# Separate completion semaphores for the projection-weight loads in the fused cross-attention and MoE kernel

A Trainium2 kernel in raw Bass, reviewed for correctness before it was run.

## The reference

~~~python
import numpy as np
import jax
import jax.numpy as jnp
def _softmax(x, axis=-1):
    return jax.nn.softmax(x, axis=axis)
def _gelu(x):
    return jax.nn.gelu(x, approximate=True)
def _silu(x):
    return jax.nn.silu(x)
def _sigmoid(x):
    return jax.nn.sigmoid(x)
def _layernorm(x, axis=-1, eps=1e-05):
    m = jnp.mean(x, axis=axis, keepdims=True)
    v = jnp.var(x, axis=axis, keepdims=True)
    return (x - m) / jnp.sqrt(v + eps)
def _scatter_add(tgt, idx, src, axis=0):
    return tgt.at[idx].add(src)
def _segment_sum(src, seg, n):
    return jax.ops.segment_sum(src, seg, n)
kernel_name = 'mk_xattn_ffn_d1_seqx_r4_4ec89c'
def setup_inputs(seed: int=0):
    np.random.seed(seed)
    _w = jnp.asarray
    def _rec_inputs():
        import jax
        import jax.numpy as jnp
        _rk = jax.random.key(seed)
        x = 7.22e-05 + 1 * jax.random.normal(jax.random.fold_in(_rk, 1), (16, 128, 256), jnp.float32)
        _lenS = 128 - jax.random.randint(jax.random.fold_in(_rk, 7), (16,), 0, max(1, 128 // 4) + 1, jnp.int32)
        _lenS2 = 128 - jax.random.randint(jax.random.fold_in(_rk, 8), (16,), 0, max(1, 128 // 4) + 1, jnp.int32)
        _ctx_1024P = jax.random.normal(jax.random.fold_in(_rk, 11), (16, 16, 256), jnp.float32)
        _ctx_1024c = jax.random.dirichlet(jax.random.fold_in(_rk, 511), 0.3 * jnp.ones((16,), jnp.float32), (16, 128))
        _ctx_1024t = jnp.einsum('bsk,bkd->bsd', _ctx_1024c, _ctx_1024P)
        _ctx_1024t = _ctx_1024t * jax.lax.rsqrt(jnp.mean(jnp.square(_ctx_1024t)) + 1e-12) * 0.953939
        ctx_1024 = 0.00191187 + 0.999416 * (_ctx_1024t + 0.3 * jax.random.normal(jax.random.fold_in(_rk, 611), (16, 128, 256), jnp.float32))
        return (x, ctx_1024)
    x, ctx_1024 = _rec_inputs()
    def _L0_xattn_setup():
        import jax, jax.numpy as jnp
        import numpy as np
        EPS = 1e-06
        def _rmsnorm(x, w, eps=EPS):
            x32 = x.astype(jnp.float32)
            var = jnp.mean(x32 * x32, axis=-1, keepdims=True)
            return (x32 * jax.lax.rsqrt(var + eps)).astype(x.dtype) * w
        key = jax.random.key(seed)
        ks = jax.random.split(key, 6)
        B, S, K, H = (4, 512, 64, 256)
        return {'hidden_states': jax.random.normal(ks[0], (B, S, H), jnp.float32), 'memory_state': jax.random.normal(ks[1], (B, K, H), jnp.float32), 'q_w': jax.random.normal(ks[2], (H, H), jnp.float32) * (1.0 / np.sqrt(H)), 'k_w': jax.random.normal(ks[3], (H, H), jnp.float32) * (1.0 / np.sqrt(H)), 'norm_w': jnp.ones((H,), jnp.float32), 'gate_w': jax.random.normal(ks[4], (H, H), jnp.float32) * 0.02, 'gate_b': jnp.zeros((H,), jnp.float32)}
    _L0_xattn_all = _L0_xattn_setup()
    _L0_xattn_in = {k: v for k, v in _L0_xattn_all.items() if k in ('q_w', 'k_w', 'norm_w', 'gate_w', 'gate_b')}
    del _L0_xattn_all
    def _L0_ffn_setup():
        import jax, jax.numpy as jnp
        import numpy as np
        S, B, D, E, C, FF = (512, 4, 256, 8, 512, 1024)
        N = S * B
        key = jax.random.key(seed)
        ks = jax.random.split(key, 7)
        return {'hidden_states': jax.random.normal(ks[0], (S, B, D), dtype=jnp.float32), 'combine_weights': jax.random.uniform(ks[1], (N, E), dtype=jnp.float32), 'top_idx': jax.random.randint(ks[2], (C, E), 0, N, dtype=jnp.int64), 'W1': jax.random.normal(ks[3], (E, D, FF), dtype=jnp.float32) * (1.0 / np.sqrt(D)), 'b1': jnp.zeros((E, FF), dtype=jnp.float32), 'W2': jax.random.normal(ks[4], (E, FF, D), dtype=jnp.float32) * (1.0 / np.sqrt(FF)), 'b2': jnp.zeros((E, D), dtype=jnp.float32)}
    _L0_ffn_all = _L0_ffn_setup()
    _L0_ffn_in = {k: v for k, v in _L0_ffn_all.items() if k in ('combine_weights', 'top_idx', 'W1', 'b1', 'W2', 'b2')}
    del _L0_ffn_all
    return {'x': x, 'ctx_1024': ctx_1024, 'L0_xattn_q_w': _L0_xattn_in['q_w'], 'L0_xattn_k_w': _L0_xattn_in['k_w'], 'L0_xattn_norm_w': _L0_xattn_in['norm_w'], 'L0_xattn_gate_w': _L0_xattn_in['gate_w'], 'L0_xattn_gate_b': _L0_xattn_in['gate_b'], 'L0_ffn_combine_weights': _L0_ffn_in['combine_weights'], 'L0_ffn_top_idx': _L0_ffn_in['top_idx'], 'L0_ffn_W1': _L0_ffn_in['W1'], 'L0_ffn_b1': _L0_ffn_in['b1'], 'L0_ffn_W2': _L0_ffn_in['W2'], 'L0_ffn_b2': _L0_ffn_in['b2']}
def reference(x, ctx_1024, L0_xattn_q_w, L0_xattn_k_w, L0_xattn_norm_w, L0_xattn_gate_w, L0_xattn_gate_b, L0_ffn_combine_weights, L0_ffn_top_idx, L0_ffn_W1, L0_ffn_b1, L0_ffn_W2, L0_ffn_b2):
    import jax
    import jax.numpy as jnp
    def _L0_xattn_ref(hidden_states, memory_state, q_w, k_w, norm_w, gate_w, gate_b):
        import jax, jax.numpy as jnp
        import numpy as np
        EPS = 1e-06
        def _rmsnorm(x, w, eps=EPS):
            x32 = x.astype(jnp.float32)
            var = jnp.mean(x32 * x32, axis=-1, keepdims=True)
            return (x32 * jax.lax.rsqrt(var + eps)).astype(x.dtype) * w
        B, S, H = hidden_states.shape
        K = memory_state.shape[1]
        scale = 1.0 / np.sqrt(H)
        normed = _rmsnorm(hidden_states, norm_w)
        v_pool = jnp.concatenate([normed, memory_state], axis=1)
        q = jnp.einsum('bsh,oh->bso', normed, q_w)
        k = jnp.einsum('bth,oh->bto', v_pool, k_w)
        logits = jnp.einsum('bsd,btd->bst', q, k) * scale
        local = jnp.tril(jnp.ones((S, S), bool))
        mask = jnp.concatenate([local, jnp.ones((S, K), bool)], axis=1)
        logits = jnp.where(mask[None], logits, -jnp.inf)
        attn = jax.nn.softmax(logits, axis=-1)
        h_tilde = jnp.einsum('bst,bth->bsh', attn, v_pool)
        alpha = jax.nn.sigmoid(jnp.einsum('bsh,oh->bso', hidden_states, gate_w) + gate_b)
        return (1.0 - alpha) * hidden_states + alpha * h_tilde
    def _L0_ffn_ref(hidden_states, combine_weights, top_idx, W1, b1, W2, b2):
        import jax, jax.numpy as jnp
        import numpy as np
        S, B, D, E, C, FF = (512, 4, 256, 8, 512, 1024)
        N = S * B
        s, b, d = hidden_states.shape
        x = hidden_states.reshape(-1, d)
        tok = top_idx.T
        gathered = x[tok]
        h = jax.nn.gelu(jnp.einsum('ecd,edf->ecf', gathered, W1) + b1[:, None, :])
        out_e = jnp.einsum('ecf,efd->ecd', h, W2) + b2[:, None, :]
        e_ids = jnp.arange(tok.shape[0])[:, None]
        w = combine_weights[tok, e_ids]
        weighted = (out_e * w[..., None]).reshape(-1, d)
        out = jnp.zeros_like(x).at[tok.reshape(-1)].add(weighted)
        return out.reshape(s, b, d)
    x = x + _L0_xattn_ref(_layernorm(x, axis=-1), ctx_1024, L0_xattn_q_w, L0_xattn_k_w, L0_xattn_norm_w, L0_xattn_gate_w, L0_xattn_gate_b)
    x = x + _L0_ffn_ref(_layernorm(x, axis=-1), L0_ffn_combine_weights, L0_ffn_top_idx, L0_ffn_W1, L0_ffn_b1, L0_ffn_W2, L0_ffn_b2)
    return x
_drawn_inputs = setup_inputs
def setup_inputs(seed=0):
    import zlib
    import numpy as np
    out = dict(_drawn_inputs(seed))
    spreads = {'L0_xattn_norm_w': (1.0, 0.6),
     'L0_xattn_gate_b': (0.0, 0.47),
     'L0_ffn_b1': (0.0, 0.1),
     'L0_ffn_b2': (0.0, 0.1)}
    factors = {}
    for name, (base, spread) in spreads.items():
        noise = np.random.default_rng([zlib.crc32(name.encode()), seed]).standard_normal(out[name].shape)
        drawn = base * np.exp(spread * noise) if base else spread * noise
        out[name] = jnp.asarray(drawn.astype(out[name].dtype))
    for name, factor in factors.items():
        out[name] = (out[name] * factor).astype(out[name].dtype)
    return out
~~~

## The kernel before

This version failed with a semaphore race:

~~~text
SemaphoreRace: PE (I-1822) waits for semaphore $106 wts_loaded >= 32, which can be met by SP (I-53) (incremented it to 16), SP (I-54) (incremented it to 32) and also by SP (I-54) (incremented it to 32), SP (I-60) (incremented it to 48): on hardware the wait may pass after either.
~~~

~~~python
import concourse.bass as bass
from concourse import mybir
from contextlib import ExitStack
def build_xattn_moe(nc, x_in, ctx_in, q_w, k_w, norm_w, gate_w, gate_b, comb_w, top_idx, W1, b1, W2, b2, out):
    F32, F32R, BF16, I32, U32 = (mybir.dt.float32, mybir.dt.float32r, mybir.dt.bfloat16,
                                 mybir.dt.int32, mybir.dt.uint32)
    ALU, ACT = mybir.AluOpType, mybir.ActivationFunctionType
    ds = bass.ds
    P = 128
    NB, S, H = x_in.shape
    N = NB * S
    KH = H // P
    NPAIR = NB // 2
    SCALE = float(H) ** -0.5
    C, NE = top_idx.shape
    FF = W1.shape[2]
    NF = FF // P
    NT = C // P
    ROW = H + NE
    LN_EPS, RMS_EPS = 1e-5, 1e-6
    PIECE = 512
    W1C = KH * FF
    WC = W1C + NF * H
    NCH = 4
    CH = WC // NCH
    DUP = 1024.0
    SKIP = 4096.0
    MASKED = -1e30
    ctx = ExitStack()
    with ctx:
        def sb(name, shape, dt=F32):
            return ctx.enter_context(nc.sbuf_tensor(name, shape, dt))
        def sem(name):
            return ctx.enter_context(nc.semaphore(name))
        rows_dram = nc.dram_tensor("token_rows", [N, ROW], F32, kind="Internal").ap()
        ident = sb("ident", [P, P])
        causal = sb("causal", [P, 2 * S])
        norm_w_bc = sb("norm_w_bc", [P, 2 * H])
        norm_wT = sb("norm_wT", [P, KH])
        gate_b_bc = sb("gate_b_bc", [P, H])
        Mqk = sb("Mqk", [P, KH, H])
        gateT = sb("gateT", [P, KH, H])
        bias_rows = sb("bias_rows", [NE * NF, P])
        biasT = sb("biasT", [P, NE * NF])
        wts = sb("wts", [P, 3, KH, H])
        x_all = sb("x_all", [P, NB * H])
        idx_all = sb("idx_all", [P, NT, NE], I32)
        idx_f = sb("idx_f", [P, NT * NE])
        idx_rows = sb("idx_rows", [P, C * NE], I32)
        x3 = x_all[:, :].rearrange("p (b h) -> p b h", h=H)
        bn6 = sb("bn6", [P, NB, 6])
        mv = sb("mv", [P, NB, 2])
        pow_in = sb("pow_in", [P, 2, NB])
        pow_out = sb("pow_out", [P, 2, NB])
        half_neg = sb("half_neg", [P, 2, NB])
        rms_t = sb("rms_t", [P, NB])
        rms = sb("rms", [P, NB])
        h = sb("h", [P, 2, 2, H])
        hn_cnat = sb("hn_cnat", [P, 2, 2 * 2 * H])
        normed = sb("normed", [P, 2, 2, H])
        hn = hn_cnat[:, 0, :].rearrange("p (s b h) -> p s b h", s=2, b=2)
        cnat = hn_cnat[:, 1, :].rearrange("p (s b h) -> p s b h", s=2, b=2)
        keysT = sb("keysT", [P, 2, KH, 2 * S])
        hnT = sb("hnT", [P, 2, KH, 2 * S])
        qT = sb("qT", [P, KH, 2 * S])
        probs = sb("probs", [P, 2, 2 * S])
        probsT = sb("probsT", [P, 2, 2, S])
        gate_t = sb("gate_t", [P, 2 * H])
        diff = sb("diff", [P, 2, H])
        x_plus_h = sb("x_plus_h", [P, 2, 2 * H])
        x2 = sb("x2", [P, 2, 2, H])
        xn2 = sb("xn2", [P, 2, 2, H])
        mx = sb("mx", [P, 2])
        neg_mx = sb("neg_mx", [P, 2])
        rsum = sb("rsum", [P, 2])
        rinv = sb("rinv", [P, 2])
        bn6b = sb("bn6b", [P, 2, 6])
        mv2 = sb("mv2", [P, 2, 2, 2])
        var_eps = sb("var_eps", [P, 2, 2])
        rstd2 = sb("rstd2", [P, 2, 2])
        shift2 = sb("shift2", [P, 2, 2])
        w_raw = sb("w_raw", [P, WC])
        w_hi = sb("w_hi", [P, 2, WC], F32R)
        w_lo = sb("w_lo", [P, 2, WC], F32R)
        x_hi = sb("x_hi", [P, 2, KH, C], F32R)
        x_lo = sb("x_lo", [P, 2, KH, C], F32R)
        g_hi = sb("g_hi", [P, 2, C], F32R)
        g_lo = sb("g_lo", [P, 2, C], F32R)
        seen = sb("seen", [P, NT, C], BF16)
        junk = sb("junk", [P, C], BF16)
        total = sb("total", [P, NT])
        factor = sb("factor", [P, NT])
        skip_f = sb("skip_f", [P, NT])
        gidx = sb("gidx", [P, 2, NT], I32)
        sidx = sb("sidx", [P, NT], I32)
        xg = x_all[:, 0:2 * NT * ROW].rearrange("p (s t r) -> p s t r", s=2, t=NT)
        accg = x_all[:, 2 * NT * ROW:2 * NT * ROW + NT * H].rearrange("p (t h) -> p t h", h=H)
        b2_bc = hn_cnat[:, :, :].rearrange("p a c -> p (a c)")
        g32 = keysT[:, :, :, :].rearrange("p f k c -> p f (k c)")
        newrow = h[:, :, :, :].rearrange("p s b h -> p (s b) h")
        banks = [ctx.enter_context(nc.psum_tensor(f"bank{i}", [P, 512], F32)) for i in range(8)]
        ps_hnT = banks[0][:, :].rearrange("p (k b t) -> p k b t", k=KH, b=2)
        ps_cT = banks[1][:, :].rearrange("p (k b t) -> p k b t", k=KH, b=2)
        ps_q = banks[2][:, :].rearrange("p (k t) -> p k t", k=KH)
        ps_log = [banks[3][:, 0:2 * S], banks[4][:, 0:2 * S]]
        ps_gate = banks[5][:, :].rearrange("p (b t) -> p b t", b=2)
        ps_pT = banks[6][:, :].rearrange("p (b j s) -> p b j s", b=2, j=2)
        ps_pv = banks[7][:, :].rearrange("p (b t) -> p b t", b=2)
        ps_up = banks[0:2]
        ps_xT = banks[2:4]
        ps_down = [b[:, 0:H] for b in banks[4:8]]
        x_in_s = [sem(f"x_loaded{g}") for g in range(4)]
        c_in_s = [sem(f"ctx_loaded{s}") for s in range(2)]
        wts_in = sem("wts_loaded")
        bc_in = sem("broadcasts_loaded")
        bias_in = sem("bias_loaded")
        b2_in = sem("b2_loaded")
        idx_in = sem("idx_loaded")
        idxrows_in = sem("idx_rows_loaded")
        comb_in = sem("combine_copied")
        w_in = [sem(f"w_chunk_loaded{c}") for c in range(NCH)]
        consts = sem("pool_constants")
        ident_rdy = sem("ident_ready")
        setup_mm = sem("setup_products")
        setup_ev = sem("setup_evacuated")
        idx_rdy = sem("idx_float_ready")
        st_x = sem("x_stats")
        pow_rdy = sem("x_pow_done")
        x_steps = sem("x_stats_steps")
        h_rdy = sem("h_ready")
        hn_rdy = sem("hn_ready")
        n_rdy = sem("normed_ready")
        hnT_mm = sem("hn_transposed")
        cT_mm = sem("context_transposed")
        hnT_ev = sem("hnT_ready")
        nT_ev = sem("normedT_ready")
        cT_ev = sem("contextT_ready")
        q_mm = sem("query_product")
        q_ev = sem("qT_ready")
        log_mm = sem("logits_product")
        log_rdy = sem("masked_logits_max")
        neg_rdy = sem("neg_max_ready")
        exp_rdy = sem("exp_done")
        pT_mm = sem("probs_transposed")
        pT_ev = sem("probsT_ready")
        gate_mm = sem("gate_product")
        gate_rdy = sem("gate_logit_ready")
        tanh_rdy = sem("tanh_done")
        pv_mm = sem("values_product")
        ri_rdy = sem("inverse_sum_ready")
        diff_rdy = sem("diff_ready")
        mix_rdy = sem("mixed_ready")
        xh_rdy = sem("x_plus_h_ready")
        x2_rdy = sem("x2_ready")
        st2 = sem("x2_stats")
        ve_rdy = sem("x2_var_eps_ready")
        rstd_rdy = sem("x2_rstd_ready")
        shift_rdy = sem("x2_shift_ready")
        xn_rdy = sem("xn2_ready")
        x2_out = [sem(f"x2_stored{s}") for s in range(2)]
        xn_out = [sem(f"xn2_stored{s}") for s in range(2)]
        whi_rdy = sem("w_hi_ready")
        wlo_rdy = sem("w_lo_ready")
        gidx_rdy = sem("gather_idx_ready")
        xg_in = [sem(f"rows_gathered{s}") for s in range(2)]
        acc_in = sem("sums_gathered")
        scat = sem("sums_scattered")
        xT_mm = sem("rows_transposed")
        xhi_rdy = sem("x_hi_ready")
        xlo_rdy = sem("x_lo_ready")
        up_mm = sem("up_product")
        g_rdy = sem("gelu_done")
        glo_rdy = sem("g_lo_ready")
        out_mm = sem("expert_output")
        accb_rdy = sem("bias_added_to_sums")
        new_rdy = sem("new_sums_ready")
        tot_rdy = sem("slot_totals")
        skip_rdy = sem("skip_ready")
        fac_rdy = sem("factor_ready")
        sidx_rdy = sem("scatter_idx_ready")
        waits_taken = sem("waits_taken")
        block = ctx.enter_context(nc.Block())
        def take_waits(eng):
            eng.sem_inc(waits_taken, 1)
        def each_item(eng, body):
            body(0, 0, 0)
            with eng.Fori(0, 3) as i:
                body(2 * i + 1, 1, i)
                body(2 * i + 2, 0, i + 1)
            body(7, 1, 3)
        def is_first(item):
            return isinstance(item, int) and item == 0
        def is_last(item):
            return isinstance(item, int) and item == 7
        def w_chunk(e, c):
            if c < KH:
                return W1[ds(e, 1), c * P:(c + 1) * P, :].rearrange("e p f -> p (e f)")
            t = NF // (NCH - KH)
            return W2[ds(e, 1), (c - KH) * t * P:(c - KH + 1) * t * P, :].rearrange("e (f p) d -> p (e f) d", p=P)
        def w_chunk_dst(c):
            dst = w_raw[:, c * CH:(c + 1) * CH]
            return dst if c < KH else dst.rearrange("p (f d) -> p f d", d=H)
        @block.sync
        def _(sp):
            x_v = x_in.rearrange("b s h -> s b h")
            c_v = ctx_in.rearrange("b s h -> s b h")
            def row_broadcast(dst, vec):
                n = vec.shape[0]
                return sp.dma_start(dst, vec.rearrange("(a h) -> a h", a=1).broadcast_to([P, n]))
            def load_x(g, b0, b1_):
                sp.dma_start(x3[:, b0:b1_, :], x_v[:, b0:b1_, :]).then_inc(x_in_s[g], 16)
            def load_ctx(p):
                sp.dma_start(cnat[:, p % 2, :, :], c_v[:, 2 * p:2 * p + 2, :]).then_inc(c_in_s[p % 2], 16)
            def load_weight(n, w):
                sp.dma_start(wts[:, n, :, :], w.rearrange("(k p) h -> p k h", p=P)).then_inc(wts_in, 16)
            load_x(0, 0, 2)
            load_weight(0, q_w)
            load_weight(1, k_w)
            load_x(1, 2, 4)
            for n in range(2):
                row_broadcast(norm_w_bc[:, n * H:(n + 1) * H], norm_w).then_inc(bc_in, 16)
            sp.dma_start(norm_wT[:, :], norm_w.rearrange("(k p) -> p k", p=P), allow_slow_non_contiguous=True)\
                .then_inc(bc_in, 16)
            load_ctx(0)
            load_weight(2, gate_w)
            row_broadcast(gate_b_bc[:, :], gate_b).then_inc(bc_in, 16)
            load_x(2, 4, 10)
            load_ctx(1)
            load_x(3, 10, NB)
            for c in range(NCH):
                sp.dma_start(w_chunk_dst(c), w_chunk(0, c)).then_inc(w_in[c], 16)
            sp.dma_start(bias_rows[:, :], b1.rearrange("e (f p) -> (e f) p", p=P)).then_inc(bias_in, 16)
            sp.dma_start(idx_all[:, :, :], top_idx.rearrange("(p t) e -> p t e", t=NT)).then_inc(idx_in, 16)
            sp.dma_start(rows_dram[:, H:ROW], comb_w).then_inc(comb_in, 16)
            out_v = out.rearrange("b s h -> s b h")
            rows_v = rows_dram.rearrange("(b s) r -> s b r", s=S)
            for p in range(1, NPAIR + 1):
                if p + 1 < NPAIR:
                    sp.wait_ge(pv_mm, p)
                    load_ctx(p + 1)
                r = p - 1
                sp.wait_ge(x2_rdy, r + 1)
                sp.dma_start(out_v[:, 2 * r:2 * r + 2, :], x2[:, r % 2, :, :]).then_inc(x2_out[r % 2], 16)
                sp.wait_ge(xn_rdy, 2 * r + 2)
                sp.dma_start(rows_v[:, 2 * r:2 * r + 2, 0:H], xn2[:, r % 2, :, :]).then_inc(xn_out[r % 2], 16)
                if p == 1:
                    row_broadcast(idx_rows[:, :], top_idx.rearrange("c e -> (c e)")).then_inc(idxrows_in, 16)
                if r % 2 == 1:
                    sp.wait_ge(wlo_rdy, r + 1)
                    sp.dma_start(w_chunk_dst(r // 2), w_chunk(1, r // 2)).then_inc(w_in[r // 2], 16)
            sp.wait_ge(pv_mm, NPAIR)
            row_broadcast(b2_bc, b2.rearrange("e h -> (e h)")).then_inc(b2_in, 16)
            with sp.Fori(2, NE) as e:
                for c in range(NCH):
                    sp.wait_ge(wlo_rdy, 8 * e - 8 + 2 * c + 2)
                    sp.dma_start(w_chunk_dst(c), w_chunk(e, c)).then_inc(w_in[c], 16)
        @block.gpsimd
        def _(pool):
            g = nc.gpsimd
            g.memset(ident[:, :], 0.0).then_inc(consts, 1)
            g.memset(half_neg[:, :, :], -0.5).then_inc(consts, 1)
            g.memset(causal[:, :], 0.0).then_inc(consts, 1)
            g.memset(seen[:, :, :], 1.0).then_inc(consts, 1)
            pool.wait_ge(consts, 4)
            g.affine_select(out=ident[:, :], in_=ident[:, :], compare_op=ALU.not_equal, fill=1.0, base=0,
                            pattern=[[-1, P]], channel_multiplier=1).then_inc(ident_rdy, 1)
            g.affine_select(out=causal[:, 0:S], in_=causal[:, 0:S], compare_op=ALU.is_ge, fill=MASKED, base=0,
                            pattern=[[-1, S]], channel_multiplier=1).then_inc(ident_rdy, 1)
            def x_powers(b0, b1_, n):
                pool.wait_ge(st_x, n)
                g.tensor_tensor(pow_out[:, :, b0:b1_], pow_in[:, :, b0:b1_], half_neg[:, :, b0:b1_], ALU.pow)\
                    .then_inc(pow_rdy, 1)
            def normed_rows(p, s):
                pool.wait_ge(hn_rdy, 2 * p + 2)
                g.tensor_tensor(normed[:, s, :, :].rearrange("p b h -> p (b h)"),
                                hn[:, s, :, :].rearrange("p b h -> p (b h)"), norm_w_bc[:, :], ALU.mult)\
                    .then_inc(n_rdy, 1)
            x_powers(0, 2, 1)
            x_powers(2, 4, 2)
            pool.wait_ge(bc_in, 64)
            normed_rows(0, 0)
            x_powers(4, NB, 3)
            for t in range(NT):
                g.affine_select(out=seen[:, t, :], in_=seen[:, t, :], compare_op=ALU.is_ge, fill=DUP, base=-t,
                                pattern=[[1, C]], channel_multiplier=-NT).then_inc(consts, 1)
            def rstd(r, s):
                pool.wait_ge(ve_rdy, r + 1)
                g.tensor_tensor(rstd2[:, s, :], var_eps[:, s, :], half_neg[:, 0, 0:2], ALU.pow).then_inc(rstd_rdy, 1)
            def attention(p, s, use):
                pool.wait_ge(h_rdy, 2 * p + 2)
                g.tensor_tensor(x_plus_h[:, s, :], x_all[:, ds(p * (2 * H), 2 * H)],
                                h[:, s, :, :].rearrange("p b h -> p (b h)"), ALU.add).then_inc(xh_rdy, 1)
                if not is_last(p):
                    normed_rows(p + 1, 1 - s)
                if not is_first(p):
                    rstd(p - 1, 1 - s)
            each_item(pool, attention)
            rstd(7, 1)
            idx = bass.IndirectOffsetOnAxis
            flat = out.rearrange("b s h -> (b s) h")
            def gather_rows(s):
                take_waits(pool)
                for t in range(NT):
                    g.indirect_dma_start(xg[:, s, t, :], None, rows_dram, idx(gidx[:, s, t:t + 1].bitcast(U32), 0))\
                        .then_inc(xg_in[s], 16)
            def gather_sums(s):
                take_waits(pool)
                for t in range(NT):
                    g.indirect_dma_start(accg[:, t, :], None, flat, idx(gidx[:, s, t:t + 1].bitcast(U32), 0))\
                        .then_inc(acc_in, 16)
            def scatter_sums(e):
                for t in range(NT):
                    pool.wait_ge(new_rdy, NT * e + t + 1)
                    take_waits(pool)
                    g.indirect_dma_start(flat, idx(sidx[:, t:t + 1].bitcast(U32), 0), newrow[:, t, :], None,
                                         bounds_check=N - 1, oob_is_err=False).then_inc(scat, 16)
            pool.wait_ge(comb_in, 16)
            for s in range(2):
                pool.wait_ge(xn_out[s], 16 * (NPAIR // 2) + 16)
                pool.wait_ge(x2_out[s], 16 * (NPAIR // 2) + 16)
            pool.wait_ge(gidx_rdy, 1)
            gather_rows(0)
            def expert(e, s, use):
                if not is_last(e):
                    pool.wait_ge(gidx_rdy, e + 2)
                    gather_rows(1 - s)
                if not is_first(e):
                    scatter_sums(e - 1)
                    pool.wait_ge(scat, 16 * NT * e)
                gather_sums(s)
            each_item(pool, expert)
            scatter_sums(7)
            pool.wait_ge(scat, 16 * NT * NE)
        @block.scalar
        def _(act):
            a = nc.scalar
            for s in range(2):
                act.sem_inc(x2_out[s], 16)
                act.sem_inc(xn_out[s], 16)
            act.wait_ge(setup_mm, 1)
            a.copy(Mqk[:, 0, :], ps_log[0]).then_inc(setup_ev, 1)
            a.copy(Mqk[:, 1, :], ps_log[1]).then_inc(setup_ev, 1)
            def normed_transposed(p):
                act.wait_ge(hnT_mm, p + 1)
                for k in range(KH):
                    a.activation(keysT[:, :, k, 0:S], ps_hnT[:, k, :, :], ACT.Copy, scale=norm_wT[:, k:k + 1])\
                        .then_inc(nT_ev, 1)
            def hn_transposed(p, s):
                a.copy(hnT[:, s, :, :], ps_hnT.rearrange("p k b t -> p k (b t)")).then_inc(hnT_ev, 1)
            def query(p):
                act.wait_ge(q_mm, p + 1)
                a.copy(qT[:, :, :], ps_q).then_inc(q_ev, 1)
            def context_transposed(p):
                act.wait_ge(cT_mm, p + 1)
                a.copy(keysT[:, :, :, S:2 * S].rearrange("p b k t -> p k b t"), ps_cT).then_inc(cT_ev, 1)
            act.wait_ge(bc_in, 64)
            normed_transposed(0)
            hn_transposed(0, 0)
            query(0)
            context_transposed(0)
            act.wait_ge(setup_mm, 2)
            a.copy(gateT[:, :, :], ps_gate).then_inc(setup_ev, 1)
            for c in range(NCH):
                act.wait_ge(w_in[c], 16)
            def normalised_x2(r, s, use):
                act.wait_ge(xn_out[s], 16 * use + 16)
                act.wait_ge(shift_rdy, r + 1)
                for b in range(2):
                    a.activation(xn2[:, s, b, :], x2[:, s, b, :], ACT.Identity, bias=shift2[:, s, b:b + 1],
                                 scale=rstd2[:, s, b:b + 1]).then_inc(xn_rdy, 1)
            def attention(p, s, use):
                for b in range(2):
                    act.wait_ge(neg_rdy, 2 * p + b + 1)
                    a.activation(probs[:, b, :], probs[:, b, :], ACT.Exp, bias=neg_mx[:, b:b + 1], scale=SCALE,
                                 accum_out=rsum[:, b:b + 1]).then_inc(exp_rdy, 1)
                if not is_last(p):
                    normed_transposed(p + 1)
                    hn_transposed(p + 1, 1 - s)
                act.wait_ge(pT_mm, p + 1)
                a.copy(probsT[:, :, :, :], ps_pT).then_inc(pT_ev, 1)
                if not is_last(p):
                    query(p + 1)
                    context_transposed(p + 1)
                act.wait_ge(gate_rdy, 2 * p + 2)
                a.activation(gate_t[:, :], gate_t[:, :], ACT.Tanh, scale=0.5).then_inc(tanh_rdy, 1)
                col = ds(p * PIECE, PIECE)
                a.copy(w_hi[:, 0, col], w_raw[:, col]).then_inc(whi_rdy, 1)
                if not is_first(p):
                    normalised_x2(p - 1, 1 - s, use if s == 1 else use - 1)
            each_item(act, attention)
            normalised_x2(7, 1, 3)
            act.wait_ge(setup_mm, 3)
            a.copy(biasT[:, :], banks[0][:, 0:NE * NF]).then_inc(setup_ev, 1)
            def x_hi_part(e, s):
                for k in range(KH):
                    act.wait_ge(xT_mm, KH * e + k + 1)
                    a.copy(x_hi[:, s, k, :], ps_xT[k][:, :]).then_inc(xhi_rdy, 1)
            x_hi_part(0, 0)
            def expert(e, s, use):
                for f in range(NF):
                    act.wait_ge(up_mm, NF * e + f + 1)
                    bias = biasT[:, ds(e * NF + f, 1)]
                    a.activation(g32[:, f % 2, :], ps_up[f % 2][:, :], ACT.Gelu_apprx_tanh, bias=bias)
                    a.activation(g_hi[:, f % 2, :], ps_up[f % 2][:, :], ACT.Gelu_apprx_tanh, bias=bias)\
                        .then_inc(g_rdy, 1)
                    if not is_last(e):
                        if f % 2 == 0:
                            act.wait_ge(w_in[f // 2], 16 * e + 32)
                        col = slice(f * PIECE, (f + 1) * PIECE)
                        a.copy(w_hi[:, 1 - s, col], w_raw[:, col]).then_inc(whi_rdy, 1)
                        if f == 4:
                            x_hi_part(e + 1, 1 - s)
            each_item(act, expert)
        @block.vector
        def _(dve):
            v = nc.vector
            steps = [0]
            def x_stats(b0, b1_, group):
                dve.wait_ge(x_in_s[group], 16)
                for b in range(b0, b1_):
                    v.bn_stats(bn6[:, b, :], x3[:, b, :]).then_inc(x_steps, 1)
                steps[0] += b1_ - b0
                dve.wait_ge(x_steps, steps[0])
                for b in range(b0, b1_):
                    v.bn_aggr(mv[:, b, :], bn6[:, b, :]).then_inc(x_steps, 1)
                steps[0] += b1_ - b0
            def x_variances(b0, b1_):
                dve.wait_ge(x_steps, steps[0])
                v.tensor_scalar(pow_in[:, 0, b0:b1_], mv[:, b0:b1_, 1], LN_EPS, None, ALU.add)
                v.tensor_scalar(pow_in[:, 1, b0:b1_], mv[:, b0:b1_, 1], 1.0 + RMS_EPS, LN_EPS * RMS_EPS,
                                ALU.mult, ALU.add).then_inc(st_x, 1)
            def x_rms(b0, b1_, n):
                dve.wait_ge(pow_rdy, n)
                v.tensor_tensor(rms_t[:, b0:b1_], pow_in[:, 1, b0:b1_], pow_out[:, 1, b0:b1_], ALU.mult)\
                    .then_inc(x_steps, 1)
                steps[0] += 1
                dve.wait_ge(x_steps, steps[0])
                v.tensor_tensor(rms[:, b0:b1_], rms_t[:, b0:b1_], pow_out[:, 0, b0:b1_], ALU.mult)\
                    .then_inc(x_steps, 1)
                steps[0] += 1
            mvf = mv[:, :, :].rearrange("p b c -> p (b c)")
            def hn_rows(p, s):
                for b in range(2):
                    v.tensor_scalar(hn[:, s, b, :], x_all[:, ds((2 * p + b) * H, H)], mvf[:, ds(4 * p + 2 * b, 1)],
                                    pow_out[:, 1, ds(2 * p + b, 1)], ALU.subtract, ALU.mult).then_inc(hn_rdy, 1)
            def h_rows(p, s, reused=True):
                if reused:
                    dve.wait_ge(xh_rdy, p - 1)
                    dve.wait_ge(diff_rdy, 2 * p - 2)
                for b in range(2):
                    v.tensor_scalar(h[:, s, b, :], x_all[:, ds((2 * p + b) * H, H)], mvf[:, ds(4 * p + 2 * b, 1)],
                                    pow_out[:, 0, ds(2 * p + b, 1)], ALU.subtract, ALU.mult).then_inc(h_rdy, 1)
            x_stats(0, 2, 0)
            x_variances(0, 2)
            x_stats(2, 4, 1)
            x_variances(2, 4)
            dve.wait_ge(pow_rdy, 1)
            hn_rows(0, 0)
            h_rows(0, 0, False)
            dve.wait_ge(pow_rdy, 2)
            hn_rows(1, 1)
            h_rows(1, 1, False)
            x_rms(0, 4, 2)
            x_stats(4, 10, 2)
            x_stats(10, NB, 3)
            x_variances(4, NB)
            dve.wait_ge(idx_in, 16)
            v.tensor_copy(idx_f[:, :], idx_all[:, :, :].rearrange("p t e -> p (t e)")).then_inc(idx_rdy, 1)
            v.tensor_copy(gidx[:, 0, :], idx_all[:, :, 0]).then_inc(gidx_rdy, 1)
            dve.wait_ge(ident_rdy, 2)
            dve.wait_ge(bc_in, 64)
            def finish_diff(p, s):
                for b in range(2):
                    if b == 0:
                        dve.wait_ge(pv_mm, p + 1)
                        dve.wait_ge(ri_rdy, p + 1)
                    v.scalar_tensor_tensor(diff[:, b, :], ps_pv[:, b, :], rinv[:, b:b + 1], h[:, s, b, :],
                                           ALU.mult, ALU.subtract).then_inc(diff_rdy, 1)
            def mix(p):
                dve.wait_ge(tanh_rdy, p + 1)
                dve.wait_ge(diff_rdy, 2 * p + 2)
                d = diff[:, :, :].rearrange("p b h -> p (b h)")
                v.scalar_tensor_tensor(d, gate_t[:, :], 1.0, d, ALU.add, ALU.mult).then_inc(mix_rdy, 1)
            def residual(p, s, use):
                dve.wait_ge(mix_rdy, p + 1)
                dve.wait_ge(xh_rdy, p + 1)
                dve.wait_ge(x2_out[s], 16 * use + 16)
                v.scalar_tensor_tensor(x2[:, s, :, :].rearrange("p b h -> p (b h)"),
                                       diff[:, :, :].rearrange("p b h -> p (b h)"), 0.5, x_plus_h[:, s, :],
                                       ALU.mult, ALU.add).then_inc(x2_rdy, 1)
            def stats2(p, s):
                dve.wait_ge(x2_rdy, p + 1)
                for b in range(2):
                    v.bn_stats(bn6b[:, b, :], x2[:, s, b, :]).then_inc(st2, 1)
            def aggr2(p, s):
                for b in range(2):
                    dve.wait_ge(st2, 4 * p + b + 1)
                    take_waits(dve)
                    v.bn_aggr(mv2[:, s, b, :], bn6b[:, b, :]).then_inc(st2, 1)
                dve.wait_ge(st2, 4 * p + 4)
                v.tensor_scalar(var_eps[:, s, :], mv2[:, s, :, 1], LN_EPS, None, ALU.add).then_inc(ve_rdy, 1)
            def shift(r, s):
                dve.wait_ge(rstd_rdy, r + 1)
                v.scalar_tensor_tensor(shift2[:, s, :], mv2[:, s, :, 0], -1.0, rstd2[:, s, :], ALU.mult, ALU.mult)\
                    .then_inc(shift_rdy, 1)
            def attention(p, s, use):
                last_use = use if s == 1 else use - 1
                if not is_first(p):
                    finish_diff(p - 1, 1 - s)
                    if not is_last(p):
                        hn_rows(p + 1, 1 - s)
                if not is_first(p):
                    dve.wait_ge(pT_mm, p)
                for b in range(2):
                    dve.wait_ge(log_mm, 2 * p + b + 1)
                    take_waits(dve)
                    v.tensor_tensor_reduce(out=probs[:, b, :], in0=ps_log[b], in1=causal[:, :], scale=1.0,
                                           scalar=-3.0e38, op0=ALU.add, op1=ALU.max, accum_out=mx[:, b:b + 1])\
                        .then_inc(log_rdy, 1)
                for b in range(2):
                    dve.wait_ge(log_rdy, 2 * p + b + 1)
                    v.tensor_scalar(neg_mx[:, b:b + 1], mx[:, b:b + 1], -SCALE, None, ALU.mult).then_inc(neg_rdy, 1)
                if not is_first(p):
                    if not is_last(p):
                        h_rows(p + 1, 1 - s)
                    mix(p - 1)
                    residual(p - 1, 1 - s, last_use)
                dve.wait_ge(gate_mm, p + 1)
                if is_first(p):
                    dve.wait_ge(x_steps, rms_steps)
                else:
                    dve.wait_ge(mix_rdy, p)
                for b in range(2):
                    v.scalar_tensor_tensor(gate_t[:, b * H:(b + 1) * H], ps_gate[:, b, :], rms[:, ds(2 * p + b, 1)],
                                           gate_b_bc[:, :], ALU.mult, ALU.add).then_inc(gate_rdy, 1)
                if is_first(p):
                    x_rms(4, NB, 3)
                else:
                    stats2(p - 1, 1 - s)
                dve.wait_ge(whi_rdy, p + 1)
                col = ds(p * PIECE, PIECE)
                v.tensor_tensor(w_lo[:, 0, col], w_raw[:, col], w_hi[:, 0, col].bitcast(F32), ALU.subtract)\
                    .then_inc(wlo_rdy, 1)
                if not is_first(p):
                    aggr2(p - 1, 1 - s)
                dve.wait_ge(exp_rdy, 2 * p + 2)
                v.reciprocal(rinv[:, :], rsum[:, :]).then_inc(ri_rdy, 1)
                if is_first(p):
                    dve.wait_ge(x_steps, steps[0])
                else:
                    shift(p - 1, 1 - s)
            rms_steps = steps[0]
            each_item(dve, attention)
            finish_diff(7, 1)
            mix(7)
            residual(7, 1, 3)
            stats2(7, 1)
            aggr2(7, 1)
            shift(7, 1)
            def x_lo_part(e, s):
                for k in range(KH):
                    dve.wait_ge(xhi_rdy, KH * e + k + 1)
                    v.tensor_tensor(x_lo[:, s, k, :], ps_xT[k][:, :], x_hi[:, s, k, :].bitcast(F32), ALU.subtract)\
                        .then_inc(xlo_rdy, 1)
            def add_bias(e):
                dve.wait_ge(acc_in, 16 * NT * (e + 1))
                dve.wait_ge(fac_rdy, e + 1)
                for t in range(NT):
                    v.scalar_tensor_tensor(accg[:, t, :], b2_bc[:, ds(e * H, H)], factor[:, t:t + 1], accg[:, t, :],
                                           ALU.mult, ALU.add).then_inc(accb_rdy, 1)
            def new_sums(e):
                dve.wait_ge(accb_rdy, NT * e + NT)
                for t in range(NT):
                    dve.wait_ge(out_mm, NT * e + t + 1)
                    v.scalar_tensor_tensor(newrow[:, t, :], ps_down[t], factor[:, t:t + 1],
                                           accg[:, t, :], ALU.mult, ALU.add).then_inc(new_rdy, 1)
            TOTALS_AT = (2, 3, 4, 5)
            rows_by_expert = idx_rows[:, :].rearrange("p (c e) -> p e c", e=NE)
            def slot_total(e, t):
                v.scalar_tensor_tensor(junk[:, :], rows_by_expert[:, ds(e, 1), :].rearrange("p a c -> p (a c)"),
                                       idx_f[:, ds(t * NE + e, 1)], seen[:, t, :], ALU.is_equal, ALU.mult,
                                       accum_out=total[:, t:t + 1]).then_inc(tot_rdy, 1)
            x_lo_part(0, 0)
            dve.wait_ge(idxrows_in, 16)
            dve.wait_ge(idx_rdy, 1)
            dve.wait_ge(consts, 4 + NT)
            dve.wait_ge(b2_in, 16)
            def expert(e, s, use):
                if not is_last(e):
                    if not is_first(e):
                        dve.wait_ge(acc_in, 16 * NT * e)
                    v.tensor_copy(gidx[:, 1 - s, :], idx_all[:, :, ds(e + 1, 1)].rearrange("p t a -> p (t a)"))\
                        .then_inc(gidx_rdy, 1)
                for f in range(NF):
                    dve.wait_ge(g_rdy, NF * e + f + 1)
                    v.tensor_tensor(g_lo[:, f % 2, :], g32[:, f % 2, :], g_hi[:, f % 2, :].bitcast(F32), ALU.subtract)\
                        .then_inc(glo_rdy, 1)
                    if f == 0 and not is_first(e):
                        new_sums(e - 1)
                    if not is_last(e):
                        col = slice(f * PIECE, (f + 1) * PIECE)
                        dve.wait_ge(whi_rdy, 8 * e + 8 + f + 1)
                        v.tensor_tensor(w_lo[:, 1 - s, col], w_raw[:, col], w_hi[:, 1 - s, col].bitcast(F32),
                                        ALU.subtract).then_inc(wlo_rdy, 1)
                        if f == 5:
                            x_lo_part(e + 1, 1 - s)
                    if f in TOTALS_AT:
                        n = TOTALS_AT.index(f)
                        if not is_first(e):
                            dve.wait_ge(tot_rdy, NT * e + n)
                        elif n:
                            dve.wait_ge(tot_rdy, n)
                        slot_total(e, n)
                    if f == 6:
                        dve.wait_ge(tot_rdy, NT * e + NT)
                        v.tensor_tensor(factor[:, :], total[:, :],
                                        xg[:, s, :, ds(e + H, 1)].rearrange("p t a -> p (t a)"), ALU.mult)\
                            .then_inc(fac_rdy, 1)
                        v.tensor_scalar(skip_f[:, :], total[:, :], DUP, SKIP, ALU.is_ge, ALU.mult).then_inc(skip_rdy, 1)
                        dve.wait_ge(skip_rdy, e + 1)
                        if not is_first(e):
                            dve.wait_ge(scat, 16 * NT * e)
                        v.tensor_tensor(sidx[:, :], skip_f[:, :],
                                        idx_f[:, :].rearrange("p (t e) -> p t e", e=NE)[:, :, ds(e, 1)]
                                        .rearrange("p t a -> p (t a)"), ALU.add).then_inc(sidx_rdy, 1)
                    if f == NF - 1:
                        add_bias(e)
            each_item(dve, expert)
            dve.wait_ge(sidx_rdy, NE)
            new_sums(7)
        @block.tensor
        def _(pe):
            t_ = nc.tensor
            pe.wait_ge(wts_in, 32)
            pe.wait_ge(ident_rdy, 2)
            for m in range(KH):
                for k in range(KH):
                    last = t_.matmul(ps_log[m], wts[:, 0, k, m * P:(m + 1) * P], wts[:, 1, k, :],
                                     start=(k == 0), stop=(k == KH - 1))
            last.then_inc(setup_mm, 1)
            def hn_transposes(p, s):
                pe.wait_ge(hn_rdy, 2 * p + 2)
                if not is_first(p):
                    pe.wait_ge(hnT_ev, p)
                for k in range(KH):
                    for b in range(2):
                        last = t_.transpose(ps_hnT[:, k, b, :], hn[:, s, b, k * P:(k + 1) * P], ident[:, :])
                last.then_inc(hnT_mm, 1)
            def context_transposes(p, s, use):
                pe.wait_ge(c_in_s[s], 16 * use + 16)
                for k in range(KH):
                    for b in range(2):
                        last = t_.transpose(ps_cT[:, k, b, :], cnat[:, s, b, k * P:(k + 1) * P], ident[:, :])
                last.then_inc(cT_mm, 1)
            def query(p):
                pe.wait_ge(nT_ev, 2 * p + 2)
                for m in range(KH):
                    for k in range(KH):
                        last = t_.matmul(ps_q[:, m, :].rearrange("p (b t) -> p b t", b=2), Mqk[:, k, m * P:(m + 1) * P],
                                         keysT[:, :, k, 0:S], start=(k == 0), stop=(k == KH - 1))
                last.then_inc(q_mm, 1)
            hn_transposes(0, 0)
            pe.wait_ge(setup_ev, 2)
            query(0)
            context_transposes(0, 0, 0)
            pe.wait_ge(wts_in, 48)
            for k in range(KH):
                for o in range(KH):
                    last = t_.transpose(ps_gate[:, k, o * P:(o + 1) * P], wts[:, 2, o, k * P:(k + 1) * P], ident[:, :])
            last.then_inc(setup_mm, 1)
            def attention(p, s, use):
                pe.wait_ge(q_ev, p + 1)
                pe.wait_ge(cT_ev, p + 1)
                for b in range(2):
                    if not is_first(p):
                        pe.wait_ge(log_rdy, 2 * p - 1 + b)
                    for k in range(KH):
                        last = t_.matmul(ps_log[b], qT[:, k, b * S:(b + 1) * S], keysT[:, b, k, :],
                                         start=(k == 0), stop=(k == KH - 1))
                    last.then_inc(log_mm, 1)
                if not is_last(p):
                    hn_transposes(p + 1, 1 - s)
                pe.wait_ge(hnT_ev, p + 1)
                if is_first(p):
                    pe.wait_ge(setup_ev, 3)
                else:
                    pe.wait_ge(gate_rdy, 2 * p)
                for b in range(2):
                    for k in range(KH):
                        last = t_.matmul(ps_gate[:, b, :], hnT[:, s, k, b * S:(b + 1) * S], gateT[:, k, :],
                                         start=(k == 0), stop=(k == KH - 1))
                last.then_inc(gate_mm, 1)
                pe.wait_ge(exp_rdy, 2 * p + 2)
                for b in range(2):
                    for j in range(2):
                        last = t_.transpose(ps_pT[:, b, j, :], probs[:, b, j * S:(j + 1) * S], ident[:, :])
                last.then_inc(pT_mm, 1)
                if not is_last(p):
                    query(p + 1)
                    context_transposes(p + 1, 1 - s, use if s == 0 else use + 1)
                pe.wait_ge(pT_ev, p + 1)
                pe.wait_ge(n_rdy, p + 1)
                if not is_first(p):
                    pe.wait_ge(diff_rdy, 2 * p)
                for b in range(2):
                    for j in range(2):
                        values = normed if j == 0 else cnat
                        last = t_.matmul(ps_pv[:, b, :], probsT[:, b, j, :], values[:, s, b, :],
                                         start=(j == 0), stop=(j == 1))
                last.then_inc(pv_mm, 1)
            each_item(pe, attention)
            pe.wait_ge(bias_in, 16)
            t_.transpose(banks[0][:, 0:NE * NF], bias_rows[:, :], ident[0:NE * NF, 0:NE * NF]).then_inc(setup_mm, 1)
            def three_passes(dst, lhs_hi, lhs_lo, rhs_hi, rhs_lo, first, last_one):
                t_.matmul(dst, lhs_hi, rhs_hi, start=first, stop=False)
                t_.matmul(dst, lhs_hi, rhs_lo, start=False, stop=False)
                return t_.matmul(dst, lhs_lo, rhs_hi, start=False, stop=last_one)
            def rows_transposed(e, s, use):
                pe.wait_ge(xg_in[s], 16 * NT * (use + 1))
                if not is_first(e):
                    pe.wait_ge(xlo_rdy, KH * e)
                for k in range(KH):
                    for t in range(NT):
                        last = t_.transpose(ps_xT[k][:, t * P:(t + 1) * P], xg[:, s, t, k * P:(k + 1) * P], ident[:, :])
                    last.then_inc(xT_mm, 1)
            def up(e, s, f):
                if f == 0:
                    pe.wait_ge(xlo_rdy, KH * e + KH)
                    pe.wait_ge(wlo_rdy, 8 * e + 4)
                if not (is_first(e) and f < 2):
                    pe.wait_ge(g_rdy, NF * e + f - 1)
                for k in range(KH):
                    c = slice(k * FF + f * P, k * FF + (f + 1) * P)
                    last = three_passes(ps_up[f % 2][:, :], w_hi[:, s, c], w_lo[:, s, c], x_hi[:, s, k, :],
                                        x_lo[:, s, k, :], k == 0, k == KH - 1)
                last.then_inc(up_mm, 1)
            def down(e, s, f):
                if f == 0:
                    pe.wait_ge(wlo_rdy, 8 * e + 8)
                pe.wait_ge(glo_rdy, NF * e + f + 1)
                for t in range(NT):
                    if f == 0 and not is_first(e):
                        pe.wait_ge(new_rdy, NT * e - NT + t + 1)
                    g = slice(t * P, (t + 1) * P)
                    c = slice(W1C + f * H, W1C + (f + 1) * H)
                    last = three_passes(ps_down[t], g_hi[:, f % 2, g], g_lo[:, f % 2, g], w_hi[:, s, c],
                                        w_lo[:, s, c], f == 0, f == NF - 1)
                    if f == NF - 1:
                        last.then_inc(out_mm, 1)
            rows_transposed(0, 0, 0)
            def expert(e, s, use):
                up(e, s, 0)
                if not is_first(e):
                    down(e - 1, 1 - s, NF - 1)
                up(e, s, 1)
                down(e, s, 0)
                for f in range(2, NF):
                    if f == 4 and not is_last(e):
                        rows_transposed(e + 1, 1 - s, use if s == 0 else use + 1)
                    up(e, s, f)
                    down(e, s, f - 1)
            each_item(pe, expert)
            down(7, 1, NF - 1)
_INS = ['x', 'ctx_1024', 'L0_xattn_q_w', 'L0_xattn_k_w', 'L0_xattn_norm_w', 'L0_xattn_gate_w', 'L0_xattn_gate_b',
        'L0_ffn_combine_weights', 'L0_ffn_top_idx', 'L0_ffn_W1', 'L0_ffn_b1', 'L0_ffn_W2', 'L0_ffn_b2']
def kernel(**inputs):
    import numpy as _np
    import concourse.bacc as _bacc
    from concourse import mybir as _mybir
    from concourse.bass_utils import run_bass_kernel_spmd as _run
    nc = _bacc.Bacc("TRN2", target_bir_lowering=False, num_devices=1)
    arrays, args = {}, []
    for name in _INS:
        a = _np.ascontiguousarray(inputs[name])
        arrays[f"in_{name}_dram"] = a
        args.append(nc.dram_tensor(f"in_{name}_dram", a.shape, _mybir.dt.from_np(a.dtype), kind="ExternalInput").ap())
    args.append(nc.dram_tensor("out_0_dram", inputs["x"].shape, _mybir.dt.float32, kind="ExternalOutput").ap())
    build_xattn_moe(nc, *args)
    r = _run(nc, [arrays], core_ids=[0])
    return r.results[0]["out_0_dram"]
~~~

## The change

The setup loads three 256×256 weights into `wts`: `q_w` and `k_w` for the folded product `Mqk`, and `gate_w` for the transposed gate matrix. PE needs the first two early and the third only after the first context transposes. The change gives the q/k pair and the gate weight a semaphore each. Each PE wait then counts exactly the loads it depends on, and the issue order of the DMAs is unchanged.

~~~diff
--- before.py
+++ after.py
@@ -110,9 +110,10 @@
         ps_xT = banks[2:4]
         ps_down = [b[:, 0:H] for b in banks[4:8]]
         x_in_s = [sem(f"x_loaded{g}") for g in range(4)]
         c_in_s = [sem(f"ctx_loaded{s}") for s in range(2)]
-        wts_in = sem("wts_loaded")
+        wts_in = sem("qk_weights_loaded")
+        gatew_in = sem("gate_weight_loaded")
         bc_in = sem("broadcasts_loaded")
         bias_in = sem("bias_loaded")
         b2_in = sem("b2_loaded")
         idx_in = sem("idx_loaded")
@@ -210,20 +211,20 @@
             def load_x(g, b0, b1_):
                 sp.dma_start(x3[:, b0:b1_, :], x_v[:, b0:b1_, :]).then_inc(x_in_s[g], 16)
             def load_ctx(p):
                 sp.dma_start(cnat[:, p % 2, :, :], c_v[:, 2 * p:2 * p + 2, :]).then_inc(c_in_s[p % 2], 16)
-            def load_weight(n, w):
-                sp.dma_start(wts[:, n, :, :], w.rearrange("(k p) h -> p k h", p=P)).then_inc(wts_in, 16)
+            def load_weight(n, w, loaded):
+                sp.dma_start(wts[:, n, :, :], w.rearrange("(k p) h -> p k h", p=P)).then_inc(loaded, 16)
             load_x(0, 0, 2)
-            load_weight(0, q_w)
-            load_weight(1, k_w)
+            load_weight(0, q_w, wts_in)
+            load_weight(1, k_w, wts_in)
             load_x(1, 2, 4)
             for n in range(2):
                 row_broadcast(norm_w_bc[:, n * H:(n + 1) * H], norm_w).then_inc(bc_in, 16)
             sp.dma_start(norm_wT[:, :], norm_w.rearrange("(k p) -> p k", p=P), allow_slow_non_contiguous=True)\
                 .then_inc(bc_in, 16)
             load_ctx(0)
-            load_weight(2, gate_w)
+            load_weight(2, gate_w, gatew_in)
             row_broadcast(gate_b_bc[:, :], gate_b).then_inc(bc_in, 16)
             load_x(2, 4, 10)
             load_ctx(1)
             load_x(3, 10, NB)
@@ -662,9 +663,9 @@
             hn_transposes(0, 0)
             pe.wait_ge(setup_ev, 2)
             query(0)
             context_transposes(0, 0, 0)
-            pe.wait_ge(wts_in, 48)
+            pe.wait_ge(gatew_in, 16)
             for k in range(KH):
                 for o in range(KH):
                     last = t_.transpose(ps_gate[:, k, o * P:(o + 1) * P], wts[:, 2, o, k * P:(k + 1) * P], ident[:, :])
             last.then_inc(setup_mm, 1)
~~~

## The check

The check is the build for the chip, then a run in the instruction-level simulator with its race detector on. The run must end, and the outputs must be finite and agree with the reference within bounds. The ways it can end:

A. it passes
B. a data race: two accesses to the same memory (SBUF, PSUM or DRAM) that nothing orders, a PSUM bank conflict among them
C. a semaphore race: a wait that different increments can meet, or an increment or clear that is not ordered with a wait and can change what the wait sees
D. deadlock or hang: instructions wait on each other for ever, whether the build finds the cycle, the simulator stops, or the run times out
E. NaN or inf turns up in an output or on the way
F. wrong values: finite, but they differ from the reference by more than the check allows
G. a read of memory that was never written or still holds another tile's data, or an access out of bounds
H. the build refuses the kernel: no space, an operand or instruction that the hardware rules do not allow, or a check of the builder such as low-precision accumulation
I. the chip stops the program with an error

## The review, before the run

**The changed waits.** `wts_in` now receives only `load_weight(0, q_w, wts_in)` and `load_weight(1, k_w, wts_in)`, which makes 32. `pe.wait_ge(wts_in, 32)` therefore needs both, whatever order they land in. `gatew_in` has one increment of 16 and one wait for 16, ahead of the transposes of `wts[:, 2, ...]`. No old use of 48 remains. By count there are about 81 semaphores, which fits.

**Other DMA semaphores, checked for the same fault.** The Trainium skill (DMA: Bandwidth & Descriptors) says a partial count does not tell which transfer landed.
- `bc_in`: four loads, and every wait is 64.
- `c_in_s[s]`: `load_ctx(p+1)` follows `pv_mm >= p`, after PE has waited for context p-1 in that slot.
- `w_in[c]`: each reload follows `wlo_rdy`, which follows ScalarE's earlier wait. Expert e waits for 16e+32, exactly e+2 loads.
- `x2_out`, `xn_out`: 16 from ScalarE plus four stores make 80, the Pool wait. Each store depends on the preceding slot wait.
- `xg_in`, `acc_in`, `scat`: batches of four, 64 per batch. The next batch starts only after the earlier wait, through `gidx_rdy` or `new_rdy`.

**Attention buffers.**
- `x_plus_h[s]` looks doubtful: Pool's `h_rdy >= 2p+2` is met before DVE's `residual(p-2)` reads the slot. However, Pool's previous trip ended in `rstd(p-2)`, which waits for `ve_rdy >= p-1`, and that follows the residual. Safe.
- `rstd2`, `shift2` and `x2`: reuse follows `tanh_rdy` in `mix`, and ScalarE's older `normalised_x2` precedes that tanh. Safe.
- `hn` and `normed`: `hn_rows(p+1)` follows `finish_diff(p-1)`, hence `pv_mm >= p`. Safe.
- `keysT`, `qT`, `probs` and `probsT` are guarded by `hnT_mm`, `cT_mm`, `q_mm` and `pT_mm` after the old readers. Safe.
- PSUM: banks 3/4 use `log_rdy >= 2p-1+b`, bank 5 `gate_rdy >= 2p`, bank 7 `diff_rdy >= 2p`. Groups sharing a bank run one after another, so a later `start` harms no open sum.

**Expert phase.**
- `xg`/`accg` end at column 3136 of 4096 in `x_all`; Pool waits for all stores first.
- `b2_bc` replaces `hn_cnat` after `pv_mm >= 8`. `g32` over `keysT` and `newrow` over `h` also start after their last readers.
- `up(e,f)` follows `down(e,f-2)` on PE, so `up_mm` protects `g32`, `g_hi` and `g_lo`.
- Piece 7 of the other weight slot is rewritten at f=7, after `down(e-1,7)`.
- `ps_up` waits for `g_rdy >= 8e+f-1`, which is the gelu two steps back. Each `ps_down[t]` has its own bank and waits for `new_rdy`.
- The first write of bank 0 follows the `biasT` copy through `xhi_rdy` and `xlo_rdy`.

**Deadlock.** For expert e: `up(e,0)`, gelu, `g_lo`, `down(e-1,7)`, `new_sums(e-1)`, scatter, `gather_sums(e)`, `add_bias(e)`. No wait points backwards. In attention, SP's trip for context p+1 depends only on trip p-1 of DVE, ScalarE and Pool, plus `pv_mm >= p`.

**Values.** `Mqk` contracts over the output index. `pow_in[:,1]` is v(1+r)+er, the composed layer and RMS norm. Tanh at half scale gives the sigmoid gate. The first duplicate slot carries count times weight; later ones total at least 1024 and index past N-1. Hi/lo splits use three products. SBUF totals about 208.6 kB of about 212,800 usable bytes.

**Least trusted place.** The four scatters of one expert write `flat` with no wait between them. Rows are disjoint by the `SKIP` rule, so no real overlap exists. A detector that took the whole indirect target would object. Likewise, `comb_w` and the `xn2` stores interleave in `rows_dram` on disjoint columns. Several same-engine hazards also rely on in-order completion.

Chances: A 67%, B 10%, C 6%, D 4%, E 1%, F 6%, G 2%, H 3%, I 1%.

Forecast: A

## The result

The version passed the check.

## Why

**The changed semaphore.** The earlier run decides this place. Its message says that `wts_loaded >= 32` could be met by I-53 and I-54, or by I-54 and I-60. If SP's loads are numbered in sequence, counting from `load_weight(0, q_w)` as I-53 makes `k_w` I-54. The x load, two norm broadcasts, `norm_wT` and the context load follow, so `gate_w` is I-60. PE could thus have begun the `Mqk` products with `k_w` and `gate_w` counted and `q_w` still in flight.

Now `load_weight(2, gate_w, gatew_in)` feeds its own semaphore. `wts_in` can reach only 32, so `pe.wait_ge(wts_in, 32)` needs both loads. `pe.wait_ge(gatew_in, 16)` needs the third.

Two small slips, both not run:
- Keeping `pe.wait_ge(wts_in, 48)` after moving the load would have left PE waiting for a value that never comes.
- Changing only the wait and not the load would have kept the reported race and left `gatew_in` at 0.

**Other DMA semaphores shared by several loads.** Each either waits for the full total or is fenced before its next load.
- `bc_in` has four loads and is waited on only at 64.
- For `w_in[c]`, SP reloads after `sp.wait_ge(wlo_rdy, 8 * e - 8 + 2 * c + 2)`. For e=2, c=0 that is 10: eight attention pieces plus two in expert 0. Those two follow ScalarE's `act.wait_ge(w_in[f // 2], 16 * e + 32)`, so the third load cannot stand in for the second.
- `x2_out[s]` gets 16 from ScalarE and four stores, which makes 80. Pool waits for `16 * (NPAIR // 2) + 16`, also 80.
- `scat` gets 64 per expert. The scatter of expert e follows `new_rdy`, and DVE's `dve.wait_ge(scat, 16 * NT * e)` stands before that.

**Slot reuse across engines.** Pool rewrites `x_plus_h[s]` in trip p without waiting directly for `residual(p-2)`. Its own trip p-1 ended in `rstd(p-2)`, which waits for `ve_rdy >= p-1`. DVE raises that after `stats2` has waited for the residual's `x2_rdy`. Dropping that `rstd` call, or moving it behind the next trip's write of `x_plus_h`, would remove the fence (not run).

**Expert pipeline.** PE issues `up(e, s, f)` after `down` of two steps earlier. ScalarE rewrites `g32` and `g_hi` only after that `up_mm`. `up` waits for `g_rdy >= NF*e+f-1`, so the second gelu that read the same `ps_up` bank is done, and the first as well if ScalarE completes in order.

**Scatters and gathers on `out`.** The four scatters of one expert each wait for `new_rdy`, but not for one another's completion. Only the first slot of each token stays in range: later ones have `total` of at least 1024 and gain 4096, so `bounds_check=N - 1` drops them. `pool.wait_ge(scat, 16 * NT * e)` separates experts. The pass shows that the detector accepted this. Why it did is not shown.

**Not settled.** The failing run reports one race and tells nothing of what lay behind it. The pass shows no margin on the values and covers only the inputs that were run.

## On a chip

The simulator pass does not settle places where one increment stands for an earlier instruction too: the first gelu into `g32` carries no increment, and DVE relies on `g_rdy` from the second. The Trainium skill (TensorE: Matmul & The Clock Gate) calls ScalarE's queue strict FIFO, but does not say there when an earlier ScalarE instruction's write is visible. Nothing shown gives a run on a chip, nor the chip's error for `Gelu_apprx_tanh` or the float32r products.

## The review in hindsight

The review forecast A and was right. The deciding step was the recount "`wts_in` now receives only" two loads, "which makes 32", together with the search for a leftover 48. The change turns the reported race into a wait that a single set of increments can meet.

The second useful step was putting the same question to `bc_in`, `c_in_s`, `w_in`, `x2_out`, `xn_out`, `xg_in`, `acc_in` and `scat`. A repair of one semaphore says nothing about its siblings, and each of these was closed by a total or by a fence before the next load.

Its handling of `x_plus_h` was also sound. It did not stop at the missing direct wait, but followed the chain through `rstd(p-2)` and `ve_rdy`. The totals of 81 semaphores and about 208.6 kB agree with a recount of the declarations.

One weakness: "Several same-engine hazards also rely on in-order completion" names no place. `sidx` is an example of relying on in-order completion, though across two engines: Pool's scatter waits for `new_rdy`, not `sidx_rdy`, and so, for experts 0 to 6, relies on DVE finishing the index before the later sums; for expert 7 `dve.wait_ge(sidx_rdy, NE)` stands before `new_sums(7)`. Naming it would have made the remark checkable. The doubt about the four scatters was fairly marked as a doubt about the detector, not about the data.

## What to carry to other kernels

When several DMAs that may be in flight together raise one semaphore, a wait below their total does not say which of them landed. Either wait for the total, give a group that is needed earlier its own semaphore, or fence the later load behind the earlier wait or behind the earlier loads' completion. After such a split, recount both sides: check that every wait equals what its own group can have delivered by that point. Then ask the same of each other DMA semaphore, because a run that stops at one race is silent about the rest.
